# A change to a kernel

A Trainium2 kernel in Tile. Each change is traced through the code before it is run; then its result is given, and at the end why.

## The inputs

From the reference program:

~~~python
kernel_name = 'mk_conv_seq_d2_conv_nhwc256_111516'
def setup_inputs(seed: int = 0):
    np.random.seed(seed)
    _w = jnp.asarray
    def _rec_inputs():
        import jax
        import jax.numpy as jnp
        _gk = jax.random.key(seed)
        x = -0.0005207 + 1.001 * jax.random.normal(jax.random.fold_in(_gk, 1), (8, 32, 32, 256), jnp.float32)
        return x
    x = _rec_inputs()
    def _L0_conv_setup():
        import jax, jax.numpy as jnp
        import numpy as np
        N_CHANNELS = 256
        N_HEADS = 4
        key = jax.random.key(seed)
        k_x, k_qkv, k_out, k_b = jax.random.split(key, 4)
        C, h = (N_CHANNELS, N_HEADS)
        x = jax.random.normal(k_x, (8, 32, 32, C), dtype=jnp.float32)
        W_qkv = jax.random.normal(k_qkv, (C, h * C * 3), dtype=jnp.float32) * C ** (-0.5)
        W_out = jax.random.normal(k_out, (h * C, C), dtype=jnp.float32) * (h * C) ** (-0.5)
        b_out = jnp.zeros((C,), dtype=jnp.float32)
        return {'x': x, 'W_qkv': W_qkv, 'W_out': W_out, 'b_out': b_out}
    _L0_conv_all = _L0_conv_setup()
    _L0_conv_in = {k: v for k, v in _L0_conv_all.items() if k in ('W_qkv', 'W_out', 'b_out', )}
    del _L0_conv_all
    def _L1_conv_setup():
        import jax, jax.numpy as jnp
        import numpy as np
        key = jax.random.key(seed)
        ks = jax.random.split(key, 8)
        B, H, W, C = (4, 64, 64, 256)
        Ck = C // 8
        x = jax.random.normal(ks[0], (B, H, W, C), dtype=jnp.float32)
        Wf = jax.random.normal(ks[1], (C, Ck), dtype=jnp.float32) * (1.0 / np.sqrt(C))
        Wg = jax.random.normal(ks[2], (C, Ck), dtype=jnp.float32) * (1.0 / np.sqrt(C))
        Wh = jax.random.normal(ks[3], (C, C), dtype=jnp.float32) * (1.0 / np.sqrt(C))
        bf = jnp.zeros((Ck,), dtype=jnp.float32)
        bg = jnp.zeros((Ck,), dtype=jnp.float32)
        bh = jnp.zeros((C,), dtype=jnp.float32)
        gamma = jax.random.normal(ks[4], (), dtype=jnp.float32) * 0.1
        return {'x': x, 'Wf': Wf, 'bf': bf, 'Wg': Wg, 'bg': bg, 'Wh': Wh, 'bh': bh, 'gamma': gamma}
    _L1_conv_all = _L1_conv_setup()
    _L1_conv_in = {k: v for k, v in _L1_conv_all.items() if k in ('Wf', 'bf', 'Wg', 'bg', 'Wh', 'bh', 'gamma', )}
    del _L1_conv_all
    return {
        "x": x,
        "L0_conv_W_qkv": _L0_conv_in["W_qkv"],
        "L0_conv_W_out": _L0_conv_in["W_out"],
        "L0_conv_b_out": _L0_conv_in["b_out"],
        "L1_conv_Wf": _L1_conv_in["Wf"],
        "L1_conv_bf": _L1_conv_in["bf"],
        "L1_conv_Wg": _L1_conv_in["Wg"],
        "L1_conv_bg": _L1_conv_in["bg"],
        "L1_conv_Wh": _L1_conv_in["Wh"],
        "L1_conv_bh": _L1_conv_in["bh"],
        "L1_conv_gamma": _L1_conv_in["gamma"],
    }
~~~

## The kernel

This version passes the check below.

~~~python
from contextlib import ExitStack
from functools import partial
import concourse.bass as bass
import concourse.tile as tile
from concourse import mybir
from concourse.bass import ts
from concourse import bass_isa
from concourse.masks import make_identity
from concourse._compat import with_exitstack
F32 = mybir.dt.float32
AF = mybir.ActivationFunctionType
ALU = mybir.AluOpType
AX = mybir.AxisListType
PSUM = bass.MemoryType.PSUM
P = 128
@with_exitstack
def kernel_body(
    ctx: ExitStack,
    tc: tile.TileContext,
    x: bass.AP,
    w_qkv: bass.AP,
    w_out: bass.AP,
    b_out: bass.AP,
    w_f: bass.AP,
    b_f: bass.AP,
    w_g: bass.AP,
    b_g: bass.AP,
    w_h: bass.AP,
    b_h: bass.AP,
    gamma: bass.AP,
    out: bass.AP,
):
    nc = tc.nc
    B, H, W, C = x.shape
    N = H * W
    HEADS = w_qkv.shape[1] // (3 * C)
    CK = w_f.shape[1]
    CC = C // P
    NT = N // P
    NB = 512
    NBLK = N // NB
    HT = NB // P
    CV = C + 4
    SCALE = C ** (-0.5)
    x_v = x.rearrange("b h w c -> b (h w) c").rearrange("b (k p t) c -> b p k (t c)", p=P, t=HT)
    out_v = out.rearrange("b h w c -> b (h w) c").rearrange("b (k p t) c -> b p k (t c)", p=P, t=HT)
    const = ctx.enter_context(tc.tile_pool(name="const", bufs=1))
    sb1 = ctx.enter_context(tc.tile_pool(name="sb1", bufs=1))
    sb2 = ctx.enter_context(tc.tile_pool(name="sb2", bufs=2))
    sb3 = ctx.enter_context(tc.tile_pool(name="sb3", bufs=3))
    HB = NB // 2
    HN = N // 2
    small = ctx.enter_context(tc.tile_pool(name="small", bufs=8))
    ps_s = ctx.enter_context(tc.tile_pool(name="ps_s", bufs=4, space=PSUM))
    ps_m = ctx.enter_context(tc.tile_pool(name="ps_m", bufs=2, space=PSUM))
    ps_a = ctx.enter_context(tc.tile_pool(name="ps_a", bufs=2, space=PSUM))
    ctx.enter_context(tc.manual_schedule(engines={mybir.EngineType.PE}))
    rows = {}
    def load_x(b):
        t = sb2.tile([P, NT, C], F32, tag="rows", name=f"x_{b}")
        for k in range(NBLK):
            nc.sync.dma_start(
                t[:, ts(k, HT), :].rearrange("p t c -> p (t c)"), x_v[b][:, k, :]
            )
        rows[b] = t
    load_x(0)
    ident = const.tile([P, P], F32, tag="ident", name="ident")
    make_identity(nc, ident)
    wqkv_v = w_qkv.rearrange("(cc p) d -> p cc d", p=P)
    wout_v = w_out.rearrange("(k p) c -> p k c", p=P)
    wh_sb = const.tile([P, CC, C], F32, tag="wh", name="wh_sb")
    wfg_sb = const.tile([P, CC, P], F32, tag="wfg", name="wfg_sb")
    bout_sb = const.tile([P, C], F32, tag="bout", name="bout_sb")
    bfg_sb = const.tile([P, 1], F32, tag="bfg", name="bfg_sb")
    bh_sb = const.tile([P, C], F32, tag="bh", name="bh_sb")
    gamma_sb = const.tile([P, 1], F32, tag="gamma", name="gamma_sb")
    def load_rest():
        with nc.allow_non_contiguous_dma(reason="small bias vectors, loaded once"):
            nc.sync.dma_start(bout_sb, b_out.partition_broadcast(P))
            for r in range(P // CK):
                w, bias = (w_f, b_f) if r < P // CK // 2 else (w_g, b_g)
                nc.sync.dma_start(
                    wfg_sb[:, :, ts(r, CK)], w.rearrange("(cc p) k -> p cc k", p=P)
                )
                nc.sync.dma_start(bfg_sb[ts(r, CK), :], bias.unsqueeze(1))
            nc.sync.dma_start(wh_sb, w_h.rearrange("(cc p) d -> p cc d", p=P))
            nc.sync.dma_start(bh_sb, b_h.partition_broadcast(P))
            nc.sync.dma_start(gamma_sb, gamma.partition_broadcast(P))
        nc.vector.tensor_scalar(bh_sb, bh_sb, gamma_sb, None, ALU.mult)
    def copy_on(i, dst, src):
        if i % 2 == 0:
            nc.vector.tensor_copy(dst, src)
        else:
            nc.scalar.copy(dst, src)
    folded = {}
    weights = {}
    wblocks = {}
    def load_weights(pair):
        t = sb3.tile([P, NT, NB], F32, tag="s", name=f"w_{pair}").rearrange("p j i -> p (j i)")
        nw, no = CC * 3 * C, CC * C
        for i in range(2):
            h = 2 * pair + i
            w = t[:, i * nw : (i + 1) * nw].rearrange("p (c d) -> p c d", c=CC)
            wo = t[:, 2 * nw + i * no : 2 * nw + (i + 1) * no].rearrange(
                "p (c d) -> p c d", c=CC
            )
            nc.scalar.dma_start(w, wqkv_v[:, :, ts(h, 3 * C)])
            nc.scalar.dma_start(wo, wout_v[:, ts(h, CC), :])
            weights[h] = w, wo
    def sum_a(eng, sums, a11, a12, a21, a22):
        s1, s2, s3, s4 = sums
        eng.tensor_tensor(s1, a21, a22, ALU.add)
        eng.tensor_tensor(s2, s1, a11, ALU.subtract)
        eng.tensor_tensor(s3, a11, a21, ALU.subtract)
        eng.tensor_tensor(s4, a12, s2, ALU.subtract)
    def sum_b(eng, sums, b11, b12, b21, b22):
        t2, t3, t4 = sums
        eng.tensor_tensor(t3, b22, b12, ALU.subtract)
        eng.tensor_tensor(b12, b12, b11, ALU.subtract)
        eng.tensor_tensor(t2, b22, b12, ALU.subtract)
        eng.tensor_tensor(t4, b21, t2, ALU.subtract)
    def seven(name, parts, operands, outs, after=None):
        banks, sbs = {}, {}
        def bank(k):
            banks[k] = ps_s.tile([P, NB], F32, tag="ps", name=f"ps{k}_{name}")
        def product(k, number, first=False):
            for i in range(parts):
                lhsT, rhs = operands(number, i)
                nc.tensor.matmul(
                    banks[k][:, ts(i, NB // parts)],
                    lhsT=lhsT,
                    rhs=rhs,
                    start=first and i == 0,
                    stop=True,
                    skip_group_check=True,
                )
        def scratch(k):
            sbs[k] = sb2.tile([P, NB], F32, tag=k, name=f"{k}_{name}")
            return sbs[k]
        def shaped(ap):
            return ap.rearrange("p (k i) -> p k i", k=parts)
        def add(dst, k, other):
            nc.vector.tensor_tensor(dst, shaped(banks[k]), shaped(other), ALU.add)
        def one():
            for k, number in (("x", 1), ("y", 6), ("z", 5)):
                bank(k)
                product(k, number, True)
            nc.scalar.copy(scratch("e1"), banks["x"])
            add(shaped(scratch("u2")), "y", sbs["e1"])
        def two():
            product("x", 2)
            product("y", 7)
            nc.scalar.copy(outs["11"](), shaped(banks["x"]))
            add(shaped(scratch("u3")), "y", sbs["e1"])
            add(outs["22"](), "z", sbs["u3"])
        def three():
            product("y", 4)
            product("z", 3)
            add(outs["21"](), "y", sbs["e1"])
            add(outs["12"](), "z", sbs["u2"])
            if after is not None:
                after()
        return [one, two, three]
    def fold_weights(h):
        wT = []
        folded[h] = []
        def turn(i, what):
            w, _ = weights[h]
            pt = ps_m.tile([P, NB], F32, tag="pm", name=f"pw{what}_{h}")
            for d in range(CC):
                for c in range(CC):
                    nc.tensor.transpose(
                        pt[:, d * C + c * P : d * C + (c + 1) * P],
                        w[:, c, i * C + d * P : i * C + (d + 1) * P],
                        ident,
                    )
            t = sb2.tile([P, NB], F32, tag=("e1", "u2", "u3")[i], name=f"w{what}T_{h}")
            copy_on(i, t, pt)
            wT.append(t.rearrange("p (d c) -> p d c", d=CC))
        def multiply(i, what):
            wqT, wkT, wvT = wT
            pm = ps_m.tile([P, NB], F32, tag="pm", name=f"p{what}_{h}")
            for c in range(CC):
                for d in range(CC):
                    nc.tensor.matmul(
                        pm[:, ts(c, C)],
                        lhsT=(wqT, wvT)[i][:, d, ts(c, P)],
                        rhs=wkT[:, d, :] if i == 0 else weights[h][1][:, d, :],
                        start=(d == 0),
                        stop=(d == CC - 1),
                    )
            t = const.tile([P, CC, C], F32, tag=f"{what}{h}", name=f"{what}{h}")
            copy_on(i, t.rearrange("p c e -> p (c e)"), pm)
            folded[h].append(t)
            if i == 0:
                sums = const.tile([P, 3, P], F32, tag=f"wt{h}", name=f"wt{h}")
                blocks = [t[:, c, ts(e, P)] for c in range(CC) for e in range(CC)]
                sum_b(nc.gpsimd, [sums[:, k, :] for k in range(3)], *blocks)
                b11, b12, b21, b22 = blocks
                wblocks[h] = dict(
                    zip((1, 2, 3, 4, 5, 6, 7), (b11, b21, b22, sums[:, 2, :], b12,
                                                sums[:, 0, :], sums[:, 1, :]))
                )
        tasks = [partial(turn, i, what) for i, what in enumerate(("q", "k", "v"))]
        tasks += [partial(multiply, i, what) for i, what in enumerate(("wqk", "wvo"))]
        return tasks
    xT_of, xblocks = {}, {}
    def transpose_rows(b, layer):
        def task(k, c):
            if (b, layer) not in xT_of:
                xT_of[b, layer] = sb2.tile([P, CC, N], F32, tag="xT", name=f"x{layer}T_{b}")
            pt = ps_m.tile([P, NB], F32, tag="pm", name=f"px{layer}_{b}_{k}_{c}")
            for t in range(HT):
                nc.tensor.transpose(
                    pt[:, ts(t, P)], rows[b][:, k * HT + t, ts(c, P)], ident
                )
            copy_on(c, xT_of[b, layer][:, c, ts(k, NB)], pt)
            if layer == 0 and (k, c) == (NBLK - 1, CC - 1):
                xT = xT_of[b, 0]
                sums = sb2.tile([P, 4, HN], F32, tag="xs", name=f"xs_{b}")
                a11, a12, a21, a22 = [xT[:, c, ts(k, HN)] for k in range(2) for c in range(CC)]
                s1, s2, s3, s4 = [sums[:, i, :] for i in range(4)]
                sum_a(nc.gpsimd, (s1, s2, s3, s4), a11, a12, a21, a22)
                xblocks[b] = dict(
                    zip((1, 2, 3, 4, 5, 6, 7), (a11, a12, s4, a22, s1, s2, s3))
                )
        return [partial(task, k, c) for k in range(NBLK) for c in range(CC)]
    def project_T(name, w, width, src, evacuate):
        def task(k, d):
            m = min(P, width - d * P)
            pm = ps_m.tile([P, NB], F32, tag="pm", name=f"pm_{name}_{d}_{k}")
            for c in range(CC):
                nc.tensor.matmul(
                    pm[:m],
                    lhsT=w()[:, c, d * P : d * P + m],
                    rhs=src()[:, c, ts(k, NB)],
                    start=(c == 0),
                    stop=(c == CC - 1),
                )
            evacuate(d, k, pm[:m])
        return [
            partial(task, k, d) for k in range(NBLK) for d in range((width + P - 1) // P)
        ]
    def project_rows(name, w, src, evacuate):
        def task(t2):
            pm = ps_m.tile([P, NB], F32, tag="pm", name=f"pr_{name}_{t2}")
            for j in range(2):
                for c in range(CC):
                    nc.tensor.matmul(
                        pm[:, ts(j, C)],
                        lhsT=src()[:, c, ts(2 * t2 + j, P)],
                        rhs=w()[:, c, :],
                        start=(c == 0),
                        stop=(c == CC - 1),
                    )
            evacuate(t2, pm.rearrange("p (t c) -> p t c", c=C))
        return [partial(task, t2) for t2 in range(NT // 2)]
    def values_tile(name):
        v = sb2.tile([P, NT, CV], F32, tag="v", name=name)
        nc.gpsimd.memset(v[:, :, C : C + 1], 1.0)
        return v
    class Layer0:
        scale = SCALE
        def __init__(self, b, h):
            self.b, self.h, self.name = b, h, f"{b}_{h}"
            self.s = {}
        def early(self):
            return transpose_rows(self.b, 0) if self.h == 0 else []
        def queries(self):
            b, h = self.b, self.h
            def quarter(d, k):
                if d == 0 and k == 0:
                    self.q = sb2.tile([P, CC, N], F32, tag="q", name=f"q_{self.name}")
                return self.q[:, d, ts(k, HN)].unsqueeze(1)
            def after():
                sums = sb2.tile([P, 3, NBLK, HB], F32, tag="qs", name=f"qs_{self.name}")
                q = self.q.rearrange("p c (k e i) -> p c e k i", k=NBLK, e=2)
                blocks = [q[:, c, e] for c in range(CC) for e in range(2)]
                sum_b(nc.gpsimd, [sums[:, k] for k in range(3)], *blocks)
                b11, b12, b21, b22 = blocks
                self.blocks = dict(
                    zip((1, 2, 3, 4, 5, 6, 7),
                        (b11, b21, b22, sums[:, 2], b12, sums[:, 0], sums[:, 1]))
                )
            return seven(
                f"q_{self.name}", 1,
                lambda number, i: (wblocks[h][number], xblocks[b][number]),
                {
                    "11": lambda: quarter(0, 0), "12": lambda: quarter(1, 0),
                    "21": lambda: quarter(0, 1), "22": lambda: quarter(1, 1),
                },
                after,
            )
        def scores(self, blk):
            n = f"{self.name}_{blk}"
            half = NT // 2
            soft = Softmax(self, blk)
            tasks = []
            for g in range(0, half, 2):
                def out(j, e, g=g):
                    return soft.tile()[:, j * half + g : j * half + g + 2, ts(e, HB)]
                tasks += seven(
                    f"{n}_{g}", 2,
                    lambda number, i, g=g: (
                        xblocks[self.b][number][:, ts(g + i, P)],
                        self.blocks[number][:, blk, :],
                    ),
                    {
                        "11": partial(out, 0, 0), "12": partial(out, 0, 1),
                        "21": partial(out, 1, 0), "22": partial(out, 1, 1),
                    },
                    partial(soft.have, [(g, g + 2), (half + g, half + g + 2)]),
                )
            return tasks
        def store_v(self, t2, pm):
            v = self.v[:, 2 * t2 : 2 * t2 + 2, :C]
            if self.h == 0:
                nc.vector.tensor_tensor(
                    v, pm, bout_sb.unsqueeze(1).broadcast_to([P, 2, C]), ALU.add
                )
            else:
                copy_on(t2, v, pm)
        def values(self):
            def start():
                self.v = values_tile(f"v_{self.name}")
            return [start] + project_rows(
                f"v_{self.name}", lambda: folded[self.h][1], lambda: xT_of[self.b, 0],
                self.store_v,
            )
        def done(self, blk):
            pass
    class Layer1:
        scale = 1.0
        def __init__(self, b):
            self.b, self.name = b, f"{b}_l1"
            self.s = {}
        def store_fg(self, d, k, pm):
            low, high, n = slice(0, P // 2), slice(P // 2, P), ts(k, NB)
            for dst, own, other in ((self.f, low, high), (self.g, high, low)):
                nc.scalar.activation(dst[own, n], pm[own], AF.Identity, bias=bfg_sb[own])
                nc.vector.tensor_copy(dst[other, n], dst[own, n])
        def early(self):
            return transpose_rows(self.b, 1)
        def queries(self):
            b = self.b
            def start():
                self.f = sb1.tile([P, N], F32, tag="f", name=f"f_{b}")
                self.g = sb1.tile([P, N], F32, tag="g", name=f"g_{b}")
            return [start] + project_T(
                f"fg_{b}", lambda: wfg_sb, P, lambda: xT_of[b, 1], self.store_fg
            )
        def values(self):
            def start():
                self.v = values_tile(f"v_{self.name}")
            return [start] + project_rows(
                f"v_{self.name}", lambda: wh_sb, lambda: xT_of[self.b, 1],
                lambda t2, pm: nc.vector.scalar_tensor_tensor(
                    self.v[:, 2 * t2 : 2 * t2 + 2, :C], pm, gamma_sb,
                    bh_sb.unsqueeze(1).broadcast_to([P, 2, C]), ALU.mult, ALU.add,
                ),
            )
        def scores(self, blk):
            n = f"{self.name}_{blk}"
            four = P // CK
            soft = Softmax(self, blk)
            def task(j0):
                pms = []
                for r in range(four):
                    pm = ps_s.tile([P, NB], F32, tag="ps", name=f"ps_{n}_{j0 + r}")
                    nc.tensor.matmul(
                        pm,
                        lhsT=self.f[ts(r, CK), ts(j0 + r, P)],
                        rhs=self.g[ts(r, CK), ts(blk, NB)],
                        start=True,
                        stop=True,
                    )
                    pms.append(pm)
                for r, pm in enumerate(pms):
                    nc.scalar.copy(soft.tile()[:, j0 + r, :], pm)
                soft.have([(j0, j0 + 2), (j0 + 2, j0 + four)])
            return [partial(task, j0) for j0 in range(0, NT, four)]
        def done(self, blk):
            nc.sync.dma_start(
                out_v[self.b][:, blk, :],
                rows[self.b][:, ts(blk, HT), :].rearrange("p t c -> p (t c)"),
            )
    class Softmax:
        def __init__(self, a, blk):
            self.a, self.blk, self.n = a, blk, f"{a.name}_{blk}"
            self.m = []
        def tile(self):
            if self.blk not in self.a.s:
                self.a.s[self.blk] = sb3.tile([P, NT, NB], F32, tag="s", name=f"s_{self.n}")
            return self.a.s[self.blk]
        def have(self, pairs):
            s, m, n = self.tile(), self.m, self.n
            t = sb1.tile([P, 2, NB], F32, tag=f"m{len(m)}", name=f"m{len(m)}_{n}")
            nc.vector.tensor_tensor(t, *[s[:, lo:hi, :] for lo, hi in pairs], ALU.max)
            m.append(t)
            if len(m) < 2:
                return
            nc.vector.tensor_tensor(m[0], m[0], m[1], ALU.max)
            smax = sb2.tile([P, NB], F32, tag="smax", name=f"smax_{n}")
            nc.vector.tensor_tensor(smax, m[0][:, 0, :], m[0][:, 1, :], ALU.max)
            cmax = sb2.tile([P, NB], F32, tag="cmax", name=f"cmax_{n}")
            nc.gpsimd.partition_all_reduce(cmax, smax, P, bass_isa.ReduceOp.max)
            for k in range(4):
                part = s[:, ts(k, NT // 4), :]
                nc.vector.tensor_tensor(
                    part, part, cmax.unsqueeze(1).broadcast_to([P, NT // 4, NB]),
                    ALU.subtract,
                )
                nc.scalar.activation(part, part, AF.Exp, scale=self.a.scale)
    def values(a, blk):
        def task(ti):
            p, v = a.s[blk], a.v
            pm = ps_a.tile([P, NB], F32, tag="pa", name=f"pa_{a.name}_{blk}_{ti}")
            for j in range(NT):
                nc.tensor.matmul(
                    pm[:, : C + 1],
                    lhsT=p[:, j, ts(ti, P)],
                    rhs=v[:, j, : C + 1],
                    start=(j == 0),
                    stop=(j == NT - 1),
                )
            r = small.tile([P, 1], F32, tag="r", name=f"r_{a.name}_{blk}_{ti}")
            nc.vector.reciprocal(r, pm[:, C : C + 1])
            acc = rows[a.b][:, blk * HT + ti, :]
            nc.vector.scalar_tensor_tensor(acc, pm[:, :C], r, acc, ALU.mult, ALU.add)
            if ti == HT - 1:
                a.done(blk)
        return [partial(task, ti) for ti in range(HT)]
    def weave(*lists):
        at = [((i + 0.5) / len(l), k, t) for k, l in enumerate(lists) for i, t in enumerate(l)]
        for _, _, t in sorted(at, key=lambda x: x[:2]):
            t()
    order = []
    for b in range(B):
        for h in range(HEADS):
            order.append(Layer0(b, h))
            if b > 0 and h == (1 if b < B - 1 else HEADS - 1):
                order.append(Layer1(b - 1))
    final = Layer1(B - 1)
    load_weights(0)
    load_rest()
    load_weights(1)
    first = order[0]
    weave(first.early() + fold_weights(0) + fold_weights(1) + first.queries())
    due = []
    for i, a in enumerate(order):
        nxt = order[i + 1] if i + 1 < len(order) else None
        if isinstance(a, Layer0) and a.h == HEADS - 1 and a.b + 1 < B:
            load_x(a.b + 1)
        early, queries = ([], []) if nxt is None else (nxt.early(), nxt.queries())
        if i == 0:
            early = [t for h in range(2, HEADS) for t in fold_weights(h)]
        own = a.values()
        for blk in range(NBLK):
            main = a.scores(blk)
            fill = [values(*due.pop(0)) if len(due) == 2 else []]
            n = len(own) // NBLK
            fill.append(own[n:] if blk else own[:n])
            if blk == 0:
                fill.append(early)
            elif isinstance(nxt, Layer0):
                n = len(main) // 2
                main = main[:n] + queries + main[n:]
            else:
                fill.append(queries)
            weave(main, *fill)
            due.append((a, blk))
    weave(values(*due[0]), final.early() + final.queries())
    weave([t for blk in range(NBLK) for t in final.scores(blk)], final.values())
    weave(values(*due[1]))
    for blk in range(NBLK):
        weave(values(final, blk))
_INS = [
    "x",
    "L0_conv_W_qkv", "L0_conv_W_out", "L0_conv_b_out",
    "L1_conv_Wf", "L1_conv_bf", "L1_conv_Wg", "L1_conv_bg",
    "L1_conv_Wh", "L1_conv_bh", "L1_conv_gamma",
]
_OUTS = [((8, 32, 32, 256), "float32")]
def kernel(**inputs):
    import numpy as _np
    import concourse.bacc as _bacc
    import concourse.tile as _tile
    from concourse import mybir as _mybir
    from concourse.bass_utils import run_bass_kernel_spmd as _run
    nc = _bacc.Bacc("TRN2", target_bir_lowering=False, num_devices=1)
    arrays, args = {}, []
    for name in _INS:
        a = _np.ascontiguousarray(inputs[name])
        arrays[f"in_{name}_dram"] = a
        args.append(nc.dram_tensor(f"in_{name}_dram", a.shape, _mybir.dt.from_np(a.dtype), kind="ExternalInput").ap())
    for i, (shape, dtype) in enumerate(_OUTS):
        dt = _mybir.dt.from_np(_np.dtype(dtype))
        args.append(nc.dram_tensor(f"out_{i}_dram", shape, dt, kind="ExternalOutput").ap())
    with _tile.TileContext(nc) as tc:
        kernel_body(tc, *args)
    r = _run(nc, [arrays], core_ids=[0])
    got = tuple(r.results[0][f"out_{i}_dram"] for i in range(len(_OUTS)))
    return got[0]
~~~

## The check

Each version is built for the chip and then run in the instruction-level simulator with its race detector on. The run must end, and the outputs must be finite and agree with the reference within bounds. A version can fail by a data race, a semaphore race, a deadlock, NaN or inf, wrong values, a read of memory that it has not written, or a refusal by the build. The simulator fills memory that was never written with NaN and refuses most reads of bytes that still belong to an earlier tile. Tile gives a tile its slot at its first write; tiles of one tag take their slots in the order in which the code first writes them, while other ready work may be reordered; a deadlock over slots is found when the kernel is built.

## Change 1, to the kernel above

~~~diff
--- before.py
+++ after.py
@@ -54,7 +54,9 @@
     ps_s = ctx.enter_context(tc.tile_pool(name="ps_s", bufs=4, space=PSUM))
     ps_m = ctx.enter_context(tc.tile_pool(name="ps_m", bufs=2, space=PSUM))
     ps_a = ctx.enter_context(tc.tile_pool(name="ps_a", bufs=2, space=PSUM))
-    ctx.enter_context(tc.manual_schedule(engines={mybir.EngineType.PE}))
+    ctx.enter_context(tc.manual_schedule(
+            engines={mybir.EngineType.PE, mybir.EngineType.DVE, mybir.EngineType.Activation}
+        ))
     rows = {}
     def load_x(b):
         t = sb2.tile([P, NT, C], F32, tag="rows", name=f"x_{b}")
@@ -107,18 +109,24 @@
             nc.scalar.dma_start(w, wqkv_v[:, :, ts(h, 3 * C)])
             nc.scalar.dma_start(wo, wout_v[:, ts(h, CC), :])
             weights[h] = w, wo
-    def sum_a(eng, sums, a11, a12, a21, a22):
+    def sum_a(sums, a11, a12, a21, a22):
+        tt = nc.vector.tensor_tensor
         s1, s2, s3, s4 = sums
-        eng.tensor_tensor(s1, a21, a22, ALU.add)
-        eng.tensor_tensor(s2, s1, a11, ALU.subtract)
-        eng.tensor_tensor(s3, a11, a21, ALU.subtract)
-        eng.tensor_tensor(s4, a12, s2, ALU.subtract)
-    def sum_b(eng, sums, b11, b12, b21, b22):
+        return [
+            partial(tt, s1, a21, a22, ALU.add),
+            partial(tt, s2, s1, a11, ALU.subtract),
+            partial(tt, s3, a11, a21, ALU.subtract),
+            partial(tt, s4, a12, s2, ALU.subtract),
+        ]
+    def sum_b(sums, b11, b12, b21, b22):
+        tt = nc.vector.tensor_tensor
         t2, t3, t4 = sums
-        eng.tensor_tensor(t3, b22, b12, ALU.subtract)
-        eng.tensor_tensor(b12, b12, b11, ALU.subtract)
-        eng.tensor_tensor(t2, b22, b12, ALU.subtract)
-        eng.tensor_tensor(t4, b21, t2, ALU.subtract)
+        return [
+            partial(tt, t3, b22, b12, ALU.subtract),
+            partial(tt, b12, b12, b11, ALU.subtract),
+            partial(tt, t2, b22, b12, ALU.subtract),
+            partial(tt, t4, b21, t2, ALU.subtract),
+        ]
     def seven(name, parts, operands, outs, after=None):
         banks, sbs = {}, {}
         def bank(k):
@@ -162,7 +170,7 @@
                 after()
         return [one, two, three]
     def fold_weights(h):
-        wT = []
+        wT, hold = [], []
         folded[h] = []
         def turn(i, what):
             w, _ = weights[h]
@@ -174,7 +182,10 @@
                         w[:, c, i * C + d * P : i * C + (d + 1) * P],
                         ident,
                     )
-            t = sb2.tile([P, NB], F32, tag=("e1", "u2", "u3")[i], name=f"w{what}T_{h}")
+            if i != 1:
+                t2 = sb1.tile([P, N], F32, tag="fg"[i // 2], name=f"w{what}T_{h}")
+                hold.append(t2)
+            t = hold[-1][:, ts(i % 2, NB)]
             copy_on(i, t, pt)
             wT.append(t.rearrange("p (d c) -> p d c", d=CC))
         def multiply(i, what):
@@ -195,7 +206,8 @@
             if i == 0:
                 sums = const.tile([P, 3, P], F32, tag=f"wt{h}", name=f"wt{h}")
                 blocks = [t[:, c, ts(e, P)] for c in range(CC) for e in range(CC)]
-                sum_b(nc.gpsimd, [sums[:, k, :] for k in range(3)], *blocks)
+                for piece in sum_b([sums[:, k, :] for k in range(3)], *blocks):
+                    piece()
                 b11, b12, b21, b22 = blocks
                 wblocks[h] = dict(
                     zip((1, 2, 3, 4, 5, 6, 7), (b11, b21, b22, sums[:, 2, :], b12,
@@ -220,7 +232,8 @@
                 sums = sb2.tile([P, 4, HN], F32, tag="xs", name=f"xs_{b}")
                 a11, a12, a21, a22 = [xT[:, c, ts(k, HN)] for k in range(2) for c in range(CC)]
                 s1, s2, s3, s4 = [sums[:, i, :] for i in range(4)]
-                sum_a(nc.gpsimd, (s1, s2, s3, s4), a11, a12, a21, a22)
+                for piece in sum_a((s1, s2, s3, s4), a11, a12, a21, a22):
+                    piece()
                 xblocks[b] = dict(
                     zip((1, 2, 3, 4, 5, 6, 7), (a11, a12, s4, a22, s1, s2, s3))
                 )
@@ -276,13 +289,15 @@
                 sums = sb2.tile([P, 3, NBLK, HB], F32, tag="qs", name=f"qs_{self.name}")
                 q = self.q.rearrange("p c (k e i) -> p c e k i", k=NBLK, e=2)
                 blocks = [q[:, c, e] for c in range(CC) for e in range(2)]
-                sum_b(nc.gpsimd, [sums[:, k] for k in range(3)], *blocks)
+                self.pieces = sum_b([sums[:, k] for k in range(3)], *blocks)
                 b11, b12, b21, b22 = blocks
                 self.blocks = dict(
                     zip((1, 2, 3, 4, 5, 6, 7),
                         (b11, b21, b22, sums[:, 2], b12, sums[:, 0], sums[:, 1]))
                 )
-            return seven(
+            def piece(k):
+                self.pieces[k]()
+            return [partial(piece, k) for k in range(4)], seven(
                 f"q_{self.name}", 1,
                 lambda number, i: (wblocks[h][number], xblocks[b][number]),
                 {
@@ -346,7 +361,7 @@
             def start():
                 self.f = sb1.tile([P, N], F32, tag="f", name=f"f_{b}")
                 self.g = sb1.tile([P, N], F32, tag="g", name=f"g_{b}")
-            return [start] + project_T(
+            return [], [start] + project_T(
                 f"fg_{b}", lambda: wfg_sb, P, lambda: xT_of[b, 1], self.store_fg
             )
         def values(self):
@@ -384,6 +399,11 @@
                 out_v[self.b][:, blk, :],
                 rows[self.b][:, ts(blk, HT), :].rearrange("p t c -> p (t c)"),
             )
+    pieces = []
+    def taken():
+        p = list(pieces)
+        pieces.clear()
+        return p
     class Softmax:
         def __init__(self, a, blk):
             self.a, self.blk, self.n = a, blk, f"{a.name}_{blk}"
@@ -404,13 +424,18 @@
             nc.vector.tensor_tensor(smax, m[0][:, 0, :], m[0][:, 1, :], ALU.max)
             cmax = sb2.tile([P, NB], F32, tag="cmax", name=f"cmax_{n}")
             nc.gpsimd.partition_all_reduce(cmax, smax, P, bass_isa.ReduceOp.max)
-            for k in range(4):
-                part = s[:, ts(k, NT // 4), :]
-                nc.vector.tensor_tensor(
-                    part, part, cmax.unsqueeze(1).broadcast_to([P, NT // 4, NB]),
-                    ALU.subtract,
-                )
-                nc.scalar.activation(part, part, AF.Exp, scale=self.a.scale)
+            parts = [s[:, ts(k, NT // 4), :] for k in range(4)]
+            def piece(k):
+                if k < 4:
+                    nc.vector.tensor_tensor(
+                        parts[k], parts[k], cmax.unsqueeze(1).broadcast_to([P, NT // 4, NB]),
+                        ALU.subtract,
+                    )
+                if k > 0:
+                    nc.scalar.activation(
+                        parts[k - 1], parts[k - 1], AF.Exp, scale=self.a.scale
+                    )
+            pieces.extend(partial(piece, k) for k in range(5))
     def values(a, blk):
         def task(ti):
             p, v = a.s[blk], a.v
@@ -445,35 +470,39 @@
     load_rest()
     load_weights(1)
     first = order[0]
-    weave(first.early() + fold_weights(0) + fold_weights(1) + first.queries())
+    sums, queries = first.queries()
+    weave(first.early() + fold_weights(0) + fold_weights(1) + queries + sums)
     due = []
     for i, a in enumerate(order):
         nxt = order[i + 1] if i + 1 < len(order) else None
         if isinstance(a, Layer0) and a.h == HEADS - 1 and a.b + 1 < B:
             load_x(a.b + 1)
-        early, queries = ([], []) if nxt is None else (nxt.early(), nxt.queries())
+        early = [] if nxt is None else nxt.early()
+        sums, queries = ([], []) if nxt is None else nxt.queries()
         if i == 0:
             early = [t for h in range(2, HEADS) for t in fold_weights(h)]
         own = a.values()
         for blk in range(NBLK):
             main = a.scores(blk)
-            fill = [values(*due.pop(0)) if len(due) == 2 else []]
+            fill = [values(*due.pop(0)) if len(due) == 2 else [], taken()]
             n = len(own) // NBLK
             fill.append(own[n:] if blk else own[:n])
             if blk == 0:
                 fill.append(early)
             elif isinstance(nxt, Layer0):
-                n = len(main) // 2
-                main = main[:n] + queries + main[n:]
+                main = queries + main
+                later = -(-len(sums) * len(queries) // (len(main) - len(queries)))
+                fill.append([lambda: None] * later + sums)
             else:
                 fill.append(queries)
             weave(main, *fill)
             due.append((a, blk))
-    weave(values(*due[0]), final.early() + final.queries())
-    weave([t for blk in range(NBLK) for t in final.scores(blk)], final.values())
-    weave(values(*due[1]))
-    for blk in range(NBLK):
-        weave(values(final, blk))
+    _, queries = final.queries()
+    weave(values(*due[0]), final.early() + queries, taken())
+    weave(final.scores(0), values(*due[1]), final.values())
+    weave(final.scores(1), taken())
+    weave(values(final, 0), taken())
+    weave(values(final, 1))
 _INS = [
     "x",
     "L0_conv_W_qkv", "L0_conv_W_out", "L0_conv_b_out",
~~~

### Trace

1. Hunks in order.
 - `manual_schedule` gains DVE and Activation beside PE, so these three keep the written order.
 - `sum_a` and `sum_b` return lists of partials on `nc.vector`.
 - `fold_weights` puts its transposed weights into tags "f" and "g" of `sb1` (bufs 1) instead of "e1", "u2", "u3".
 - Folding and `transpose_rows` run the pieces at once.
 - `Layer0.queries` returns (four pieces, three tasks); `Layer1.queries` returns ([], tasks).
 - `Softmax.have` defers subtract and exp as five entries of `pieces`, drained by `taken()`.
 - The driver puts queries before scores, pads the sums with no-ops, and reorders the tail.

2. Shapes: N = 1024, NT = 8, NBLK = 2, NB = 512, HB = 256, HN = 512, CC = 2. Layer 0 has half = 4, so g = 0 and 2: two `seven` groups, six score tasks. Layer 1 has `range(0, 8, 4)`: two score tasks.

3. Fold tiles. Does `hold[-1][:, ts(i % 2, NB)]` address right? i = 0 makes an "f" tile, columns 0:512. i = 1 reuses it, columns 512:1024. i = 2 makes "g", since `"fg"[1]`, columns 0:512. `multiply(0)` reads both halves of f, `multiply(1)` reads g. The next head's `turn(0)` takes f only after `multiply(0)` of the head before it, being one list. The first `Layer1` f and g come after L0(0,3) begins, long after heads 2 and 3 are folded in item 0. With one slot each, every earlier reader is written earlier. Both tags already were 4096 bytes, so no growth.

4. `sum_b` on the Vector engine: all operands are SBUF fp32 starting at partition 0; `sums[:, k]` and `q[:, c, e]` are both [128, 2, 256]. The order t3, b12 -= b11, t2, t4 is kept, and t2 reads the new b12 as before. The engine is legal for this. The Trainium skill says a same-engine read after write on VectorE needs a semaphore; Tile records these accesses and places it.

5. Can a `piece(k)` run before `after()` has set `self.pieces`? It would be a build error. Layer 0 current: main has 3 + 6 = 9 tasks, third query at 2.5/9 = 0.278. `later = -(-12 // 6)` = 2, list of 6, first sum at 2.5/6 = 0.417. Layer 1 current: main has 3 + 2 = 5, third query at 2.5/5 = 0.5; later = ceil(12/2) = 6, list of 10, first sum at 6.5/10 = 0.65. Last sum is at 0.95, in the same weave, before the next item's scores. The opening weave is one list with sums after queries. The pieces always follow.

6. Are the queries early for their inputs? They stand at the start of block 1. `xblocks[b+1]` is set by `early` in block 0 of L0(b,3); `wblocks[2]` and `[3]` are filled in item 0 block 0, and first used in item 1 block 1. Written in time.

7. Deferred softmax. `taken()` is evaluated when block n's fill is built, and holds block n-1's five entries, all appended when the second `have` ran. Entry 0 subtracts part 0; entries 1 to 3 subtract part k and exp part k-1; entry 4 exps part 3. All four parts get both. `values` of block n-2 are popped at block n, so exp precedes them by a whole weave. First trip: block 0 takes an empty list, no values. Block 2 pops block 0, whose pieces ran in block 1.

8. Tag "s", bufs 3: block n writes while n-1 gets exp and n-2 is read. Block n-3 was last read in weave n-1. At the start the two weight tiles hold two slots; block 0 takes the third, block 1 needs pair 0's (read in the opening weave), block 2 needs pair 1's (read in item 0 block 0). No cycle.

9. `cmax`, bufs 2: cmax of n-1 is last read before cmax of n is written, so at most two are live; cmax of n-2 finished in weave n-1. "m0" and "m1" are done inside `have`; the deferred part does not read them.

10. PSUM under three in-order engines. `ps_s` has four banks, `seven` holds x, y, z. The next `one` takes the free bank, then x's and y's, whose last readers stand in `two` and `three`, written earlier. Queries and scores are one list, so no two groups interleave. Layer 1 scores use four banks evacuated in the same task. `ps_m` and `ps_a` tiles open and close in one task. Does the accumulation survive? `seven` is unedited: the start matmul clears the bank's bits, the other half overwrites, as the Trainium skill's PSUM page describes.

11. Tags q and qs, bufs 2: current and next are live, earlier ones ended. `xT`: for b up to 5, x1T of b is made in L0(b+1,1) block 0, over x0T_b, last read in L0(b,3). x1T_6, made in L0(7,3) block 0, replaces x0T_6. `rows`: x_{b+1} needs x_{b-1}'s slot, whose `done` ran during L0(b,2), before L0(b,3).

12. Tail. due = L1(6) blocks 0 and 1. Weave one: values of block 0, final early and queries, pieces of block 1. The rows of batch 7 are complete, as L0(7,3) values ran in L1(6)'s two blocks. f and g of L1(6) have no more readers. Weave two: final scores 0, values of L1(6) block 1 (exp done), final v in the slot of L0(7,3). s slot: L1(6) block 0 is finished. Weave three: `final.scores(1)` with `taken()` holding block 0's five. Weave four: values 0 with block 1's pieces. Weave five: values 1. No piece is lost or late.

13. ACT queue order: `load_weights` DMAs lead, with free slots. Exp waits on DVE subtract, that on GpSimd's reduce, that on an earlier smax. Every wait points to earlier written work; GpSimd's v memset needs a v slot whose readers are also earlier.

14. Weighing: no fault was met. The riskiest new access is the deferred exp on an s tile against its `values` reader two blocks later; `taken()` in each fill, built before the weave, closes it. The forecast is a pass, with some residue for the builder's handling of the wider manual order.

Verdict before the run: it passes the check (chance of passing: 90 in 100).

### Result

The version passed the check. It also gave the right result on a Trainium2 chip.

## Why change 1 passed

A near version deadlocked:

~~~text
DeadlockException: Deadlock detected!
Tile v_0_2_845 (needed by I-846, InstMemset from kernel.py::273) is waiting for a slot of tag 'v' of pool 'sb2' (bufs=2); all of that tag's slots are held by v_0_0_287, v_0_1_553.
Tile x_2_2552 (needed by I-2553, InstDMACopy from kernel.py::64) is waiting for a slot of tag 'rows' of pool 'sb2' (bufs=2); all of that tag's slots are held by x_0_81, x_1_1102.
Tile psz_q_0_1_435 (needed by I-436, InstMatmult from kernel.py::137) is waiting for a slot of tag 'ps' of pool 'ps_s' (bufs=4); all of that tag's slots are held by psx_q_0_1_431, psy_0_0_1_0_405, psy_q_0_1_433, psz_0_0_1_0_408.
[cut]
~~~

From that version to this one:

~~~diff
--- before.py
+++ after.py
@@ -491,7 +491,7 @@
                 fill.append(early)
             elif isinstance(nxt, Layer0):
-                n = len(main) // 3
-                main = main[:n] + queries + main[n:]
-                fill.append([lambda: None] * 5 + sums)
+                main = queries + main
+                later = -(-len(sums) * len(queries) // (len(main) - len(queries)))
+                fill.append([lambda: None] * later + sums)
             else:
                 fill.append(queries)
~~~

The easiest place to break is the order of `ps` banks: `ps_s` has `bufs=4`, and each `seven` group opens x, y and z in `one`, keeps x open through `two`, and keeps y and z open through `three`. The last reader of bank x is in `two`; those of y and z are in `three`. `main = queries + main` puts the query group's three tasks wholly before the two score groups, so each next `one` finds the fourth bank, then x's, then y's, with every reader already written.

The near version used `n = len(main) // 3`. With six score tasks that is 2, so the queries stood between `two` and `three` of the first score group. The message fits: the slots are held by `psx_q_0_1_431`, `psy_q_0_1_433`, `psy_0_0_1_0_405` and `psz_0_0_1_0_408`, and `psz_q_0_1_435` waits. The two score banks are released only by the score group's `three`, whose matmuls stand later in the fixed PE order. The `v` and `rows` waits are likely consequences further down.

The rule comes from the code and the message: under a manual PE order, a tile whose first write is on PE cannot wait for a slot whose release depends on PE work written later. The starting kernel's `len(main) // 2` gave 3, a group boundary, which protected it there.

The trace in hindsight. The forecast was right. Step 10 decided it, but one reason in it is false: "Queries and scores are one list, so no two groups interleave". The near version also had one list, and its groups did interleave. What holds them apart is that the three queries are placed at index 0, a group boundary. Its bank sequence (free, then x's, then y's) recounts correctly. Step 14 named the deferred exp as the riskiest access and passed over the bank order that the near run broke. The other counts hold, among them 0.278, 0.417, 0.65 and 0.95 in step 5 and the three "s" slots in step 8. The pass settles step 14's doubt about the wider manual order for this build, and the chip run gave the right result.

To carry over. When tasks that hold PSUM tiles across several steps are moved within a fixed PE order, check that the insertion index falls on a group boundary, and count the open banks against `bufs` at that point. Being in one list does not by itself keep groups apart.
